# A change to a kernel

A Trainium2 kernel in raw Bass for eight cores. Each change is traced through the code before it is run; then its result is given, and at the end why.

## The inputs

From the reference program:

~~~python
kernel_name = 'mk_hybrid_d2_jaxref_r8_7bf472'
~~~

The reference program's inputs, by name, type and shape, before any split over the cores:

~~~text
L0_attn_a_hidden_states: float32 [4, 512, 256]
L0_attn_a_in_proj_w: float32 [512, 256]
L0_attn_a_gate_proj_w: float32 [512, 256]
L0_attn_a_out_proj_w: float32 [256, 512]
L0_attn_a_conv_weight: float32 [512, 4]
L0_attn_a_conv_bias: float32 [512]
L0_attn_a_dt_w: float32 [8, 64]
L0_attn_a_dt_b: float32 [8]
L0_attn_a_A_log: float32 [8, 64]
L0_attn_a_B: float32 [8, 64]
L0_attn_a_C: float32 [8, 64]
L0_attn_a_D: float32 [8, 64]
L0_attn_b_Wq: float32 [256, 256]
L0_attn_b_Wk: float32 [64, 256]
L0_attn_b_Wv: float32 [64, 256]
L0_attn_b_memory: float32 [64, 64]
L0_attn_b_memory_norm: float32 [64, 1]
L0_attn_b_memory_weight: float32 [1]
L0_ffn_SU_ug: float32 [256]
L0_ffn_SU_dp: float32 [1024]
L0_ffn_Wscale_ug: float32 [2048]
L0_ffn_Wscale_dp: float32 [256]
L0_ffn_W_up: float32 [1024, 256]
L0_ffn_W_gate: float32 [1024, 256]
L0_ffn_W_down: float32 [256, 1024]
L1_attn_a_W_c: float32 [256, 64]
L1_attn_a_b_c: float32 [64]
L1_attn_a_W_d: float32 [64, 768]
L1_attn_a_b_d: float32 [768]
L1_attn_a_W_o: float32 [256, 256]
L1_attn_a_b_o: float32 [256]
L1_attn_b_w_attn: float32 [256, 288]
L1_attn_b_w_out: float32 [256, 256]
L1_ffn_ln1_w: float32 [256]
L1_ffn_ln2_w: float32 [256]
L1_ffn_Wq: float32 [256, 256]
L1_ffn_Wk: float32 [256, 256]
L1_ffn_Wv: float32 [256, 256]
L1_ffn_Wo: float32 [256, 256]
L1_ffn_A: float32 [256, 16]
L1_ffn_B: float32 [16, 1024]
L1_ffn_W_in_base: float32 [1024, 256]
L1_ffn_W_up_base: float32 [1024, 256]
L1_ffn_W_down: float32 [256, 1024]
~~~

## The kernel

This version passes the check below. Parts that the changes do not touch are left out, as marked.

~~~python
from contextlib import ExitStack
import concourse.bass as bass
from concourse import mybir
P = 128
F32 = mybir.dt.float32
BF16 = mybir.dt.bfloat16
ALU = mybir.AluOpType
ACT = mybir.ActivationFunctionType
AX = mybir.AxisListType
CORES = 8
SEQS, T, D = 4, 512, 256
SHARERS = CORES // SEQS
TT = T // P
HALVES = 2
H = T // HALVES
HT = H // P
DK = D // P
INNER = 512
CT = INNER // P
TAPS = 4
# ... lines 21 to 25 left out
HEADS = 16
# ... lines 27 to 38 left out
MIXED = ["ssm", "ffn", "local", "ffn", "latent", "modulated", "shared", "modulated"]
LAST = len(MIXED) - 1
# ... lines 41 to 45 left out
    def next(self, key, by=1):
        self.count += by
        self.values[key] = self.count
        return self.sem, by
    def at(self, key):
        return self.sem, self.values.get(key, 1)
class Bank:
    def __init__(self, tensor, filled, act, dve):
        self.t, self.filled, self.act, self.dve = tensor, filled, act, dve
        self.fills = {"act": 0, "dve": 0}
        self.last = None
    def wait_free(self, pe):
        if self.last:
            pe.wait_ge((self.act if self.last == "act" else self.dve).sem, self.fills[self.last])
    def will_drain(self, engine):
        self.fills[engine] += 1
        self.last = engine
    def fill(self, key, engine):
        self.will_drain(engine)
        return self.filled.next(key)
# ... lines 66 to 70 left out
    kind = MIXED[l]
# ... lines 72 to 81 left out
    kind = MIXED[l]
# ... lines 83 to 121 left out
    return next((a, b) for a, b in SPANS if a <= n < b)
# ... lines 123 to 127 left out
def first_half_ahead():
    def parts(s, what, *names):
        return [(name, 2, s, what) for name in names or LEVELS]
    def early(a, b):
        return [("early", n) for n in range(a, b) if split(n)]
    return [("nT", 1, 0), ("hid", 1, 0, 0), ("nT", 1, 1), ("fold_down", 2), ("hid", 1, 0, 1), ("fold_down", 3), ("hid", 1, 0, 2),
            ("wo_a",), ("hid", 1, 0, 3), ("hid", 1, 1, 0), ("down", 1, 0), ("hid", 1, 1, 1), ("added", 1, 0), ("stats", 2, 0),
            ("norm", 2, 0), ("hid", 1, 1, 2), ("nT", 2, 0), ("projection", 2, 0, "k"), ("projection", 2, 0, "q"),
            *parts(0, "k", "rest"), *parts(0, "q", "rest"), ("hid", 1, 1, 3), *parts(0, "k", "second", "parted"),
            *parts(0, "q", "second", "parted"), ("values", 2, 0), *[("elu", 2, 0, i) for i in range(ELU_PARTS)],
            ("down", 1, 1), ("added", 1, 1), ("stats", 2, 1), *early(0, 1), ("norm", 2, 1), *early(1, 4), ("nT", 2, 1),
            ("projection", 2, 1, "k"), *early(4, 5), *parts(1, "k", "rest"), ("projection", 2, 1, "q"), *early(5, 6),
# ... lines 140 to 146 stand in the diff
    later = {}
    gaps = {}
    def spread_out(stages, a, b, weights=WORK):
        total = sum(weight(x, weights) for x in stages)
# ... lines 151 to 162 left out
    early, late2 = cut(2, 0, 3)
    spread_out(early, 2 * (FIRST[2, 1, 0] + 2), 2 * (FIRST[2, 1, 0] + 16))
    spread_out(onward(4, 0), 2 * (FIRST[4, 1, 0] + 2), 2 * (FIRST[5, 0, 0] - LEAD))
    early, late4 = cut(4, 1, 6)
    spread_out(early, 2 * (FIRST[5, 0, 0] + 2), 2 * (FIRST[5, 0, 0] + 14))
    between, late5 = cut(5, 0, 8)
    early, late5 = late5[:3], late5[3:]
# ... lines 170 to 172 left out
    after = {0: merged(late2, onward(2, 1), 7), 1: merged(late4, between, 0),
             2: merged(late5, onward(5, 1), 4),
             3: merged(late6, onward(6, 1), 4),
             4: [("hT", LAST, 0), ("rank", LAST, 0)] + hidden_stages(LAST, 0) + [("store",)]}
# ... lines 177 to 213 left out
    ring, drained = {}, [-3, -2, -1]
# ... lines 215 to 217 left out
        ring[key], drained[i] = i, until
    for n, stage in enumerate(PLAN):
        name, *args = stage
        m, at = rows_of(stage), 10 * n
# ... lines 222 to 255 left out
def build(nc, d, out, values):
    with ExitStack() as ctx:
# ... lines 258 to 279 left out
        conv_w = sb("conv_w", [P, CT, TAPS])
        ssm_vec = sb("ssm_vec", [P, 5, CT])
# ... lines 282 to 308 left out
        ssm_in, at = cut(small, 0, [P, DK, INNER])
        ssm_gate, at = cut(small, at, [P, DK, INNER])
        ssm_out, at = cut(small, at, [P, CT, D])
        loc_q, at = cut(small, at, [P, DK, D])
        loc_kv, at = cut(small, at, [P, DK, 2, 64])
        loc_mem, at = cut(small, at, [P, DK, 4 * 65])
        mod_qkv, at = cut(small, 0, [P, DK, 3 * D])
        mod_b, at = cut(small, at, [P, FF])
        lat_vb, at = cut(small, at, [P, D])
        lat_ob, at = cut(small, at, [P, D])
        sh_q, at = cut(wide[:, 0, :], 0, [P, DK, 2, D])
        sh_o, at = cut(wide[:, 0, :], at, [P, DK, D])
        sh_k, at = cut(wide[:, 0, :], at, [P, DK, 2, P])
        sh_v, at = cut(wide[:, 0, :], at, [P, DK, 16])
        sh_rot, at = cut(wide[:, 0, :], at, [P, 2, T])
        x_own, at = cut(wide[:, 0, :], at, [P, HT, D])
        nrm_own, at = cut(wide[:, 0, :], at, [P, HT, D])
        nT_own, at = cut(wide[:, 0, :], at, [P, DK, H])
        modT, at = cut(wide[:, 0, :], at, [RANK, H])
        rankT, at = cut(wide[:, 0, :], at, [P, HALVES, H])
        x = sb("x", [P, TT, D])
        nrm = sb("nrm", [P, TT, D])
        nT = sb("nT", [P, DK, T])
# ... lines 332 to 347 left out
        exact = sb("exact", [P, 2, T])
        rest = sb("rest", [P, 2, T])
        part = sb("part", [P, 4, 3, T], BF16)
        probs = sb("probs", [P, 2, 4, H])
# ... lines 352 to 355 left out
        oT = sb("oT", [P, 2, H])
        recip = sb("recip", [P, HT, 4])
        hT = sb("hT", [P, DK, T])
        rotated = hT[:, 0, :]
# ... lines 360 to 366 stand in the diff
        sa, at = cut(q_all, at, [P, 2, T])
        su, at = cut(q_all, at, [P, 2, T])
        comb, at = cut(q_all, at, [P, CT, T])
        ss = silu_g[:, 0, :]
# ... lines 371 to 374 left out
        stage_ug, at = cut(k_all, 0, [P, 2, DK * FF])
        stage_ug = stage_ug.rearrange("p w (k f) -> p w k f", k=DK)
        stage_down, at = cut(k_all, at, [P, FJ, D])
        stage_wo, at = cut(k_all, at, [P, DK, D])
        had, at = cut(k_all, at, [P, P])
        had_minus, at = cut(k_all, at, [P, P])
        ff_out, at = cut(k_all, at, [P, D])
# ... lines 382 to 388 stand in the diff
        ssm_w_in = signal("ssm_w_in")
        ssm_gate_in = signal("ssm_gate_in")
        late_in = signal("late_in")
# ... lines 392 to 394 left out
        vec_in = signal("vec_in")
        first_in = signal("first_in")
        fold_in = signal("fold_in")
# ... lines 398 to 425 left out
        conv_tap = signal("conv_tap")
        skipped = signal("skipped")
        zeros_set = signal("zeros_set")
        ssm_x = signal("ssm_x")
        ssm_dve = signal("ssm_dve")
# ... lines 431 to 444 left out
        def ring(*key):
            return single[RING[key]]
        def tiles(s):
            return slice(HT * s, HT * s + HT)
        def tokens(s):
            return slice(H * s, H * s + H)
# ... lines 451 to 470 left out
        def stack(engine, l, s, what, level):
# ... lines 472 to 482 left out
            for r, term in enumerate(TERMS8 if kind == "local" else TERMS16):
# ... lines 484 to 487 left out
                src = part[0:rows_in(l, what), n, level, 0:columns_in(l, what)]
                if what == "k" and kind in ("local", "shared"):
                    dst = keys_of(l)[rows, 0:8, tokens(s)]
                elif what == "k":
                    dst = keys_of(l)[rows, :, tokens(s)]
                elif kind == "local":
                    dst = q_pairs[s][rows, :, :]
                else:
                    dst = q_alone[s][rows, :, :]
                sig = pool_stacked if on_pool(s, what, level) else stacked[s][what]
                engine.dma_start(dst, src).then_inc(*sig.next(l, 16))
        def on_pool(s, what, level):
            return what == "k" and s == 1 and level in POOL_LEVELS
        def wait_stacked(engine, l, s, what):
# ... lines 502 to 508 stand in the diff
                def product(dst, pairs):
                    for i, (w, v) in enumerate(pairs):
                        last = nc.tensor.matmul(dst, w, v, start=i == 0, stop=i == len(pairs) - 1)
                    return last
                def to_channels(b, src, t0):
                    for c in range(DK):
                        for t in range(HT):
                            last = nc.tensor.transpose(by_half(b)[:, c, t * P:t * P + P],
                                                       src[:, t0 + t, c * P:c * P + P], ident[:, :])
                    return last
                def nT_(l, s):
# ... lines 520 to 527 left out
                    to_channels(b, nrm, HT * s).then_inc(*b.fill(("nT", l, s), "act"))
                def nT_own_():
                    b = ring("nT_own")
                    b.wait_free(pe)
                    pe.wait_ge(*own_ready.at(HALVES - 1))
                    to_channels(b, nrm_own, 0).then_inc(*b.fill("nT_own", "act"))
                def hT_(l, s):
# ... lines 535 to 538 left out
                    to_channels(b, heads_out, HT * s).then_inc(*b.fill(("hT", l, s), "act"))
                def latent_c(l, s):
                    b = ring("c", l, s)
                    pe.wait_ge(*resident.at("all"))
                    pe.wait_ge(*ring("nT", l, s).act.at(("nT", l, s)))
                    b.wait_free(pe)
                    product(b.t[:, 0:H], [(lat_c[:, k, :], nT[:, k, tokens(s)]) for k in range(DK)])\
                        .then_inc(*b.fill(("c", l, s), "dve"))
                def projection(l, s, what):
                    kind = MIXED[l]
                    if kind == "shared":
                        pe.wait_ge(*shared_in.at("all"))
                    if kind == "modulated":
                        pe.wait_ge(*scaled.at("all"))
                    own = l == LAST and what == "q"
                    src, cols = (nT_own, slice(0, H)) if own else (nT, tokens(s))
# ... lines 555 to 558 left out
                    else:
                        pe.wait_ge(*ring("nT", l, s).act.at(("nT", l, s)))
                    if kind == "local":
                        pe.wait_ge(*first_in.at("all"))
                    if kind == "shared":
# ... lines 564 to 569 left out
                        last.then_inc(*b.fill(("proj", l, s, what), "dve"))
# ... lines 571 to 573 left out
                    for c in range(DK):
                        o = (what == "k") * D + c * P
                        dst = by_half(b)[:, c, :]
# ... lines 577 to 587 left out
                def values_of(l, s):
# ... lines 589 to 591 left out
                    for t in range(HT):
                        ts = slice((HT * s + t) * P, (HT * s + t + 1) * P)
                        dst = by_half(b)[:, t, :]
# ... lines 595 to 630 left out
                def early_scores(m):
# ... lines 632 to 651 left out
                def scores(n):
# ... lines 653 to 672 left out
                    last.then_inc(*b.fill(("scores", n), "act"))
                def values_product(n):
# ... lines 675 to 685 left out
                    pe.wait_ge(*score[n % 2].act.at(("exp", n)))
# ... lines 687 to 693 left out
                def turn_out(q):
                    b = ring("turned", q)
                    b.wait_free(pe)
                    pe.wait_ge(*pv.act.at(q))
                    for t in range(HT):
                        last = nc.tensor.transpose(b.t[:, t * P:t * P + P], oT[:, q % 2, t * P:t * P + P], ident[:, :])
                    last.then_inc(*b.fill(("turned", q), "dve"))
                def out_product(l, s):
# ... lines 702 to 708 left out
                    last.then_inc(*b.fill(("out", l, s), "dve"))
                def mlp_input(l, s):
                    return (nT_own, slice(0, H)) if l == LAST else (nT, tokens(s))
                def rank(l, s):
                    src, cols = mlp_input(l, s)
# ... lines 714 to 716 left out
                    product(b.t[0:RANK, H:2 * H], [(mod_a[:, k, :], src[:, k, cols]) for k in range(DK)])
                    pe.wait_ge(*ring("hT", l, s).act.at(("hT", l, s)))
                    product(b.t[0:RANK, 0:H], [(mod_oa[:, k, :], hT[:, k, tokens(s)]) for k in range(DK)])\
                        .then_inc(*b.fill(("rank", l, s), "dve"))
                def hid(l, s, j):
                    kind = MIXED[l]
                    i = int(kind == "modulated")
                    src, cols = mlp_input(l, s)
                    if j == 0:
# ... lines 726 to 734 stand in the diff
                        o = slice((2 * j + c) * P, (2 * j + c + 1) * P)
                        ts = slice(c * H, c * H + H)
                        product(b.t[:, 1, ts], [(up_w[i][:, k, o], src[:, k, cols]) for k in range(DK)])
                    for c in range(2):
                        o = slice((2 * j + c) * P, (2 * j + c + 1) * P)
                        ts = slice(c * H, c * H + H)
                        for k in range(DK):
                            last = nc.tensor.matmul(b.t[:, 0, ts], gate_w[i][:, k, o], src[:, k, cols], start=k == 0,
                                                    stop=kind != "modulated" and k == DK - 1)
                        if kind == "modulated":
                            if j == 0 and c == 0:
                                pe.wait_ge(*ring("rank", l, s).dve.at(("rank", l, s)))
                            last = nc.tensor.matmul(b.t[:, 0, ts], mod_b[:, o], rankT[:, s, :], start=False, stop=True)
                    last.then_inc(*b.fill(("hid", l, s, j), "dve"))
                def down(l, s):
# ... lines 750 to 752 left out
                    if not i:
                        pe.wait_ge(*down_folded.at("down"))
                    for t in range(HT):
                        for j in range(FJ):
                            if t == 0 and j % 2 == 0:
                                pe.wait_ge(*score[HIDS[l, s, j // 2] % 2].dve.at(("hid", l, s, j // 2)))
                            last = nc.tensor.matmul(by_half(b)[:, t, :], hidden[s][:, j, t * P:t * P + P],
                                                    down_w[i][:, j, :], start=j == 0, stop=j == FJ - 1)
                    last.then_inc(*b.fill(("down", l, s), "dve"))
                def fold_wide(i):
                    w, k, n = folds[i]
                    b, cols = fold_bank(i), slice(n * T, n * T + T)
                    b.wait_free(pe)
                    product(b.t[:, :], [(had[:, :], stage_ug[:, w, 0, cols]),
                                        ((had, had_minus)[k][:, :], stage_ug[:, w, 1, cols])])\
                        .then_inc(*b.fill(("fold", i), "act"))
                def fold_down(i):
                    b = ring("fold_down", i)
                    b.wait_free(pe)
                    pe.wait_ge(*butterfly.at("down"))
                    nc.tensor.matmul(b.t[:, :], had[:, :], down_w[0][:, 2 * i:2 * i + 2, :].rearrange("p j d -> p (j d)"),
                                     start=True, stop=True).then_inc(*b.fill(("fold_down", i), "dve"))
                def wo_a():
                    b = ring("wo_a")
                    pe.wait_ge(*wo_in.at("all"))
                    b.wait_free(pe)
                    for k in range(DK):
# ... lines 780 to 800 stand in the diff
                    def to_dt(c):
                        b = single[0]
                        if c == 0:
                            b.wait_free(pe)
                        pe.wait_ge(*ssm_x.at(c))
                        last = nc.tensor.matmul(b.t[0:SSM_HEADS, :], dt_w[:, c, :], sx[:, c, :],
                                                start=c == 0, stop=c == CT - 1)
                        if c == CT - 1:
                            last.then_inc(*b.fill("dt", "dve"))
                    pe.wait_ge(*ssm_gate_in.at("all"))
# ... lines 811 to 826 stand in the diff
                    def to_heads(c):
                        b = single[1 + c % 2]
                        b.wait_free(pe)
                        nc.tensor.matmul(b.t[:, :], spread[:, c, :], dt8, start=True, stop=True)\
                            .then_inc(*b.fill(("dtc", c), "dve"))
                    def to_out(c):
                        if c == 0:
                            out_bank.wait_free(pe)
                        pe.wait_ge(*comb_ready.at(c))
                        for t in range(TT):
                            last = nc.tensor.matmul(out_bank.t[:, t // 2, t % 2 * D:t % 2 * D + D], comb[:, c, t * P:t * P + P],
                                                    ssm_out[:, c, :], start=c == 0 and t % 2 == 0, stop=c == CT - 1 and t % 2 == 1)
                            if c == CT - 1 and t % 2 == 1:
# ... lines 840 to 857 stand in the diff
                        m = rows_of(stage)
                        if name == "step" and real(args[0]):
                            scores(args[0])
                        if m is not None:
# ... lines 862 to 866 left out
                            values_product(n)
                    if peaks_at(stage) is not None:
                        turn_peaks(peaks_at(stage))
                    if turned_at(stage) is not None:
# ... lines 871 to 877 stand in the diff
            def _(dve):
                def link(ins):
                    ins.then_inc(*dve_link.next("link"))
# ... lines 881 to 884 left out
                def var(l, s):
# ... lines 886 to 889 left out
                    if l == 1:
                        b = score[0]
                        dve.wait_ge(*b.filled.at(("out", 0, s)))
# ... lines 893 to 906 left out
                def norm(l, s):
                    dve.wait_ge(*rstd_ready.at((l, s)))
                    if l:
                        dve.wait_ge(*ring("nT", l - 1, s).filled.at(("nT", l - 1, s)))
# ... lines 911 to 929 left out
                def rotate_shared(l, s, what):
# ... lines 931 to 937 left out
                    src = [b.t[:, k, 0:c].rearrange("p (c t) -> p c t", c=heads) for k in range(2)]
                    if i in rest_from:
                        dve.wait_ge(*part_ready.at(rest_from[i]))
                    dve.wait_ge(*shared_in.at("all"))
# ... lines 942 to 948 left out
                def left_over(l, s, what):
# ... lines 950 to 965 left out
                    if MIXED[l] == "latent":
                        for k in range(DK):
                            cols = slice(k * H, k * H + H)
# ... lines 969 to 978 left out
                def elu(l, s, i):
# ... lines 980 to 988 left out
                    elif i < ELU_PARTS - 1:
                        n = T // (ELU_PARTS - 3)
                        cols = slice((i - 2) * n, (i - 1) * n)
# ... lines 992 to 1037 left out
                def early_peaks_of(m):
# ... lines 1039 to 1043 left out
                def finish_quad(q):
# ... lines 1045 to 1056 left out
                    if kind == "local" and j == QUADS - 1:
                        cols = slice(g * P, g * P + P)
                        link(nc.vector.scalar_tensor_tensor(x[:, tiles(s), cols], heads_out[:, tiles(s), cols], mem_w[:, 1:2],
                                                            x[:, tiles(s), cols], ALU.mult, ALU.add))
                def add_out(l, s):
                    b = ring("out", l, s)
                    dve.wait_ge(*b.filled.at(("out", l, s)))
                    drain(b, nc.vector.tensor_tensor(x[:, tiles(s), :], x[:, tiles(s), :], by_half(b), ALU.add))
# ... lines 1065 to 1068 left out
                def rank(l, s):
                    b = ring("rank", l, s)
                    dve.wait_ge(*mod_done.at((l, s)))
                    dve.wait_ge(*rank_blank.at("rank"))
                    nc.vector.scalar_tensor_tensor(rankT[0:RANK, s, :], b.t[0:RANK, H:2 * H], 0.1, modT[:, :],
                                                   ALU.mult, ALU.mult).then_inc(*b.dve.next(("rank", l, s)))
                def hid(l, s, j):
# ... lines 1076 to 1078 left out
                    gate = silu_g[:, n % 2, :]
                    link(nc.vector.scalar_tensor_tensor(gate, gate, 1.0, b.t[:, 0, :], ALU.add, ALU.mult))
                    if MIXED[l] == "ffn":
# ... lines 1082 to 1086 left out
                        last.then_inc(*b.dve.next(("hid", l, s, j)))
                        return
                    nc.vector.scalar_tensor_tensor(hidden[s][:, 2 * j:2 * j + 2, :].rearrange("p j t -> p (j t)"),
                                                   b.t[:, 1, :], 0.5, gate, ALU.mult, ALU.mult)\
                        .then_inc(*b.dve.next(("hid", l, s, j)))
                def added(l, s):
                    b = ring("down", l, s)
                    dve.wait_ge(*b.filled.at(("down", l, s)))
                    dst = x_own[:, :, :] if l == LAST else x[:, tiles(s), :]
                    drain(b, nc.vector.tensor_tensor(dst, dst, by_half(b), ALU.add), ("down", l, s))
                def wo_a():
                    b = ring("wo_a")
                    dve.wait_ge(*b.filled.at("oa"))
                    drain(b, nc.vector.tensor_copy(mod_oa[:, :, :], b.t[:, 0:DK * RANK].rearrange("p (k r) -> p k r", k=DK)), "oa")
                    dve.wait_ge(*mod_in.at("all"))
# ... lines 1102 to 1104 left out
                def fold_down(i):
                    b = ring("fold_down", i)
                    dve.wait_ge(*b.filled.at(("fold_down", i)))
                    for j in range(2 * i, 2 * i + 2):
                        last = nc.vector.scalar_tensor_tensor(down_w[0][:, j, :], b.t[:, j % 2 * D:j % 2 * D + D],
                                                              ff_sign[:, DK + j:DK + j + 1], ff_out[:, :], ALU.mult, ALU.mult)
                    last.then_inc(*b.dve.next(("fold_down", i)))
                    dve.wait_ge(b.dve.sem, b.dve.count)
                    if i == 3:
                        pv.will_drain("dve")
                        dve.wait_ge(*pv.act.at(("fold", len(folds) - 1)))
                        nc.vector.memset(pv.t[:, :], 0.0).then_inc(*pv.dve.next("zeros"))
                        dve.wait_ge(*pv.dve.at("zeros"))
                        dve.wait_ge(*prep_act.at("memory"))
# ... lines 1119 to 1139 stand in the diff
                    b = single[0]
                    z, r, e, u = soft[:, 0, :], soft[:, 1, :], soft2[:, 0, :], soft2[:, 1, :]
                    dve.wait_ge(*b.filled.at("dt"))
                    link(nc.vector.tensor_scalar(r, b.t[0:SSM_HEADS, :], dt_b[:, :], 0.0, op0=ALU.add, op1=ALU.max))
                    nc.vector.scalar_tensor_tensor(z, r, -2.0, b.t[0:SSM_HEADS, :], ALU.mult, ALU.add).then_inc(*b.dve.next("dt"))
                    dve.wait_ge(*sign_in.at("all"))
                    nc.vector.tensor_scalar(ff_sign[:, 0:DK], ff_sign[:, 0:DK], 1.0 / 16, None, op0=ALU.mult)
                    nc.vector.tensor_scalar(ff_sign[:, DK:], ff_sign[:, DK:], 1.0 / 32, None, op0=ALU.mult)
                    nc.vector.tensor_scalar(had_minus[:, :], had[:, :], -1.0, None, op0=ALU.mult).then_inc(*ssm_dve.next("signs"))
                    dve.wait_ge(*ssm_act.at("e"))
                    nc.vector.tensor_scalar(u, e, 1.0, None, op0=ALU.add).then_inc(*ssm_dve.next("u"))
                    dve.wait_ge(*ssm_dve.at("u"))
# ... lines 1152 to 1154 left out
                    nc.vector.tensor_tensor(dt8, r, z, ALU.add).then_inc(*dt_ready.next(l))
                    dve.wait_ge(*dt_ready.at(l))
                    for c in range(CT):
                        b = single[1 + c % 2]
                        dve.wait_ge(*decays.at(c))
                        drain(b, nc.vector.scalar_tensor_tensor(su[:, c % 2, :], b.t[:, :], ssm_vec[:, 2, c:c + 1],
# ... lines 1161 to 1164 left out
                        link(nc.vector.scalar_tensor_tensor(y, ss, ssm_vec[:, 3, c:c + 1], y, ALU.mult, ALU.add))
                        dve.wait_ge(*score[c // 2].act.at(("gates", c // 2)))
                        nc.vector.scalar_tensor_tensor(y, sg[:, c, :], 1.0, y, ALU.add, ALU.mult).then_inc(*comb_ready.next(c))
                        dve.wait_ge(*comb_ready.at(c))
                    dve.wait_ge(*scale_in.at("all"))
                    link(nc.vector.tensor_scalar(ff_scale[:, 1, :], ff_scale[:, 1, :], 0.5, None, op0=ALU.mult))
                    link(nc.vector.tensor_tensor(ff_scale[:, 0, :], ff_scale[:, 0, :], ff_scale[:, 1, :], ALU.mult))
                stacked_from = {}
                rest_from = {}
# ... lines 1174 to 1180 stand in the diff
                    if m is not None:
                        row_peaks(m, 0)
                        row_peaks(m, 1)
                    if turned_at(stage) is not None:
# ... lines 1185 to 1188 left out
            def _(act):
                def evacuate(b, key, dst):
                    act.wait_ge(*b.filled.at(key))
                    nc.scalar.activation(dst, by_half(b), ACT.Copy).then_inc(*b.act.next(key))
                def first(l, s, what):
# ... lines 1194 to 1201 left out
                    act.wait_ge(*b.filled.at(("proj", l, s, what)))
                    if elu_input(l, what):
                        nc.scalar.activation(part[:, n, 0, :], b.t[:, :], ACT.Copy)
                        nc.scalar.activation(exact[:, s, :], b.t[:, :], ACT.Copy).then_inc(*b.act.next(("proj", l, s, what)))
                    elif kind == "latent":
                        for k in range(DK):
                            cols = slice(k * H, k * H + H)
                            last = nc.scalar.activation(part[:, n, 0, cols], b.t[:, cols], ACT.Identity,
                                                        bias=lat_db[:, i * DK + k:i * DK + k + 1])
# ... lines 1211 to 1219 left out
                def elu(l, s, i):
# ... lines 1221 to 1223 left out
                    nc.scalar.activation(sigma[:, :, :], sigma[:, :, :], ACT.Tanh, scale=0.5).then_inc(*sigma_act.next((l, s)))
                def values_of(l, s):
# ... lines 1226 to 1229 left out
                    act.wait_ge(*b.filled.at(("v", l, s)))
                    act.wait_ge(*ones_set.at("ones"))
                    vt, vs = by_half(b), values_at(l)[:, tiles(s), :, :]
                    if kind == "local":
                        dst, src = vs[:, :, 0:8, 0:8], vt[:, :, 0:64].rearrange("p t (h d) -> p t h d", h=8)
                    elif kind == "shared":
                        dst, src = vs[:, :, 0, 0:16], vt[:, :, 0:16]
                    else:
                        dst, src = vs[:, :, :, 0:16], vt.rearrange("p t (h d) -> p t h d", h=HEADS)
                    nc.scalar.activation(dst, src, ACT.Copy).then_inc(*b.act.next(("v", l, s)))
                def step(n):
# ... lines 1241 to 1243 left out
                    act.wait_ge(*b.filled.at(("scores", n)))
# ... lines 1245 to 1247 left out
                    nc.scalar.activation(probs[:, n % 2, :, q0:],
                                         b.t[:, :, :].rearrange("p a (b t) -> p (a b) t", b=2)[:, :, q0:], ACT.Exp,
                                         scale=(8.0 if MIXED[l] == "local" else 16.0) ** -0.5)\
                        .then_inc(*b.act.next(("exp", n)))
                def peaks_out(q):
                    b = ring("peaks", q)
                    act.wait_ge(*b.filled.at(("peaks", q)))
# ... lines 1255 to 1259 left out
                def out_quad(q):
                    l, s, g, j = QUAD_LIST[q]
                    act.wait_ge(*pv_done.at(4 * q + last_tile(l, s)))
                    if q >= 2:
                        act.wait_ge(*ring("turned", q - 2).filled.at(("turned", q - 2)))
                    nc.scalar.activation(oT[:, q % 2, :], pv.t[:, 0:H], ACT.Copy).then_inc(*pv.act.next(q))
                def hid(l, s, j):
                    n = HIDS[l, s, j]
                    b = score[n % 2]
                    act.wait_ge(*b.filled.at(("hid", l, s, j)))
                    if n >= 2:
                        before = [key for key, m in HIDS.items() if m == n - 2][0]
                        act.wait_ge(*b.dve.at(("hid", *before)))
                    if MIXED[l] == "ffn":
                        for c in range(2):
                            ts = slice(c * H, c * H + H)
                            last = nc.scalar.activation(silu_g[:, n % 2, ts], b.t[:, 0, ts], ACT.Tanh,
                                                        scale=ff_scale[:, 1, 2 * j + c:2 * j + c + 1])
                        last.then_inc(*silu_done.next(n))
                        return
                    nc.scalar.activation(silu_g[:, n % 2, :], b.t[:, 0, :], ACT.Tanh, scale=0.5).then_inc(*silu_done.next(n))
                def rank(l, s):
                    b = ring("rank", l, s)
                    act.wait_ge(*b.filled.at(("rank", l, s)))
                    nc.scalar.activation(modT[:, :], b.t[0:RANK, 0:H], ACT.Tanh).then_inc(*mod_done.next((l, s)))
                def fold_wide(i):
                    w, k, n = folds[i]
                    b = fold_bank(i)
# ... lines 1288 to 1305 stand in the diff
                            .then_inc(*skipped.next(c))
                    def gates(i):
                        b = score[i]
                        act.wait_ge(*b.filled.at(("gates", i)))
                        nc.scalar.activation(sg[:, 2 * i:2 * i + 2, :], b.t[:, :, :], ACT.Tanh, scale=0.5)\
                            .then_inc(*b.act.next(("gates", i)))
                    def decays_of(c):
                        b = single[1 + c % 2]
                        act.wait_ge(*b.filled.at(("dtc", c)))
                        if c >= 2:
# ... lines 1316 to 1333 stand in the diff
                    act.wait_ge(*single[0].dve.at("dt"))
                    nc.scalar.activation(e, z, ACT.Exp, bias=dt_b[:, :]).then_inc(*ssm_act.next("e"))
                    act.wait_ge(*ones_set.at("ones"))
                    nc.scalar.activation(blank[:, :], values_[0][:, 0, 0, 0:1], ACT.Ln).then_inc(*ssm_act.next("table"))
                    act.wait_ge(*ssm_act.at("table"))
                    act.wait_ge(*ssm_dve.at("u"))
                    nc.scalar.activation(z, u, ACT.Ln).then_inc(*ssm_act.next("ln"))
# ... lines 1341 to 1357 stand in the diff
                stages = {"nT": lambda l, s: evacuate(ring("nT", l, s), ("nT", l, s), nT[:, :, tokens(s)]),
# ... lines 1359 to 1365 stand in the diff
                        step(args[0])
                    if name == "step_on" and args[0] % 4 == 0 and in_span(args[0], args[0] - 1):
                        out_quad(args[0] // 4 - 1)
                    if name == "last_quad":
# ... lines 1370 to 1375 left out
            def _(pool):
# ... lines 1377 to 1413 left out
                def prepare():
                    pool.wait_ge(*down_in.at("all"))
                    src, dst = stage_down, down_w[0]
                    for bit in (1, 2, 4):
                        for d in range(2):
                            cols = slice(d * P, d * P + P)
                            a, b = (v[:, :, cols].rearrange("p (a two b) d -> p two a b d", two=2, b=bit) for v in (src, dst))
                            combine([a[:, 0], a[:, 1]], [b[:, 0], b[:, 1]], "down")
                        src, dst = dst, src
                def scale_mod(n):
                    wt, i = ((gate_w[1], 1), (up_w[1], 1), (mod_qkv, 0))[n // DK]
                    k = n % DK
                    pool.wait_ge(*(mod_in if i else small_in).at("all"))
                    alone(scaled, "all", nc.gpsimd.tensor_scalar, wt[:, k, :], wt[:, k, :], mod_ln[:, i, k:k + 1], None,
                          op0=ALU.mult)
# ... lines 1429 to 1567 left out
        "ssm_in": tiles(get(m, "in_proj_w").T), "ssm_gate": tiles(get(m, "gate_proj_w").T),
# ... lines 1569 to 1601 left out
    for core in range(CORES):
# ... lines 1603 to 1621 left out
~~~

## The check

Each version is built for the chip and then run in the instruction-level simulator with its race detector on. The run must end, and the outputs must be finite and agree with the reference within bounds. A version can fail by a data race, a semaphore race, a deadlock, NaN or inf, wrong values, a read of memory that it has not written, or a refusal by the build. The simulator fills memory that was never written with NaN and refuses most reads of bytes that still belong to an earlier tile. The race detector takes semaphore waits and drains, with what follows from them, as order. Queue order serves between TensorE's matmuls and transposes, except in the row-tile case below; on another engine it does not order a compute instruction's write after an earlier compute instruction's read, whatever the distance. It also counts as data races, when nothing orders them, two engines on one PSUM bank and 32-partition quadrant, reads included; two matmuls from different row tiles of one tiling mode into one bank and quadrant; and two Pool instructions in which different Q7 cores both read or both write the same 16 partitions, the cores being counted from each operand's start partition. A wait on an engine's compute instruction covers its earlier compute instructions. Most reads of SBUF or PSUM bytes last written under another tensor's name are refused, padding included.

## Change 1, to the kernel above

~~~diff
--- before.py
+++ after.py
@@ -140,7 +140,7 @@
             *parts(1, "k", "second", "parted"), ("memory", 2, 0), *early(6, 8), *parts(1, "q"), ("values", 2, 1)]
 def make_plan():
     plan = [(name, 0, s) for s in range(HALVES) for name in ("stats", "norm")]
-    plan += [("nT", 0, s) for s in range(HALVES)] + [("ssm", 0)]
+    plan += [(name, 0, s) for s in range(HALVES) for name in ("nT", "conv")] + [("ssm", 0)]
     plan += [(name, 1, s) for name in ("stats", "norm") for s in range(HALVES)]
     plan += [("fold_down", i) for i in range(HALVES)]
     plan += first_half_ahead()
@@ -360,7 +360,6 @@
         sigma = hT[:, 1, :].rearrange("p (c t) -> p c t", c=DK)
         spread = part[0:SSM_HEADS, :, :, :].rearrange("p a b t -> p (a b t)")[:, 0:2 * CT * P].bitcast(F32)
         spread = spread.rearrange("p (c t) -> p c t", c=CT)
-        conv = exact
         q_all = stacks[:, 0:2, :].rearrange("p a n -> p (a n)")
         sx, at = cut(q_all, 0, [P, CT, T])
         sg, at = cut(q_all, at, [P, CT, T])
@@ -382,7 +381,11 @@
         score = [bank(f"score{i}", [P, 2, T]) for i in range(2)]
         single = [bank(f"row{i}", [P, T]) for i in range(3)]
         pv = bank("pv", [P, T])
-        conv_banks = [(b, b.t[:, :]) for b in single] + [(score[1], score[1].t[:, 1, :])]
+        def conv_bank(s, c):
+            if s == 0:
+                return score[c // 2], score[c // 2].t[:, c % 2, 0:H]
+            b = [*single, pv][c]
+            return b, b.t[:, 0:H + TAPS - 1]
         def fold_bank(n):
             return (single[0], pv)[n % 2]
         x_in = [signal(f"x_in{s}") for s in range(HALVES)]
@@ -502,7 +505,7 @@
             engine.wait_ge(*stacked[s][what].at(l))
             if any(on_pool(s, what, level) for level in range(3)):
                 engine.wait_ge(*pool_stacked.at(l))
-        folds = [(w, k, n) for w in range(2) for k in range(DK) for n in range(2)]
+        folds = [(w, k, n) for n in range(2) for w in range(2) for k in range(DK)]
         with nc.Block() as block:
             @block.tensor
             def _(pe):
@@ -726,9 +729,10 @@
                         if kind == "modulated":
                             pe.wait_ge(*scaled.at("all"))
                         else:
-                            for u in range(len(folds) - 2, len(folds)):
-                                pe.wait_ge(*fold_bank(u).act.at(("fold", u)))
                             pe.wait_ge(*ring("nT", l, s).act.at(("nT", l, s)))
+                    if kind == "ffn":
+                        for u in range(4 * (j // 2) + 2, 4 * (j // 2) + 4):
+                            pe.wait_ge(*fold_bank(u).act.at(("fold", u)))
                     b = score[HIDS[l, s, j] % 2]
                     b.wait_free(pe)
                     for c in range(2):
@@ -780,21 +784,21 @@
                         last = product(b.t[:, k * RANK:k * RANK + RANK],
                                        [(stage_wo[:, k2, k * P:k * P + P], mod_a[:, k2, :]) for k2 in range(DK)])
                     last.then_inc(*b.fill("oa", "dve"))
+                def conv(l, s):
+                    if s == 0:
+                        pe.wait_ge(*ssm_w_in.at("all"))
+                    pe.wait_ge(*ring("nT", l, s).act.at(("nT", l, s)))
+                    cols = slice(s * (H - TAPS + 1), T if s else H)
+                    for c in range(CT):
+                        b, dst = conv_bank(s, c)
+                        if s:
+                            b.wait_free(pe)
+                        product(dst, [(ssm_in[:, k, c * P:c * P + P], nT[:, k, cols]) for k in range(DK)])\
+                            .then_inc(*b.fill(("conv", s, c), "dve"))
                 def ssm(l):
-                    pe.wait_ge(*ssm_w_in.at("all"))
-                    for s in range(HALVES):
-                        pe.wait_ge(*ring("nT", l, s).act.at(("nT", l, s)))
-                        for c in range(CT):
-                            b, dst = conv_banks[c]
-                            if s == 0:
-                                b.wait_free(pe)
-                            last = product(dst[:, tokens(s)], [(ssm_in[:, k, c * P:c * P + P], nT[:, k, tokens(s)]) for k in range(DK)])
-                            if s == HALVES - 1:
-                                last.then_inc(*b.fill(("ssm_x", c), "dve"))
                     def gate(c):
                         b = score[c // 2]
-                        if c != 2:
-                            b.wait_free(pe)
+                        b.wait_free(pe)
                         last = product(b.t[:, c % 2, :], [(ssm_gate[:, k, c * P:c * P + P], nT[:, k, :]) for k in range(DK)])
                         if c % 2:
                             last.then_inc(*b.fill(("gates", c // 2), "act"))
@@ -811,16 +815,12 @@
                     gate(0)
                     pe.wait_ge(*vec_in.at("vec"))
                     to_dt(0)
-                    gate(1)
                     to_dt(1)
-                    gate(2)
                     to_dt(2)
                     to_dt(3)
+                    gate(1)
+                    gate(2)
                     gate(3)
-                    pe.wait_ge(*fold_in.at("all"))
-                    pe.wait_ge(*ssm_dve.at("signs"))
-                    fold_wide(0)
-                    fold_wide(1)
                     pe.wait_ge(*late_in.at("all"))
                     pe.wait_ge(*dt_ready.at(l))
                     out_bank = score[0]
@@ -840,18 +840,20 @@
                                 last.then_inc(*out_bank.fill(("out", l, t // 2), "dve"))
                     to_heads(0)
                     to_heads(1)
+                    pe.wait_ge(*fold_in.at("all"))
+                    pe.wait_ge(*ssm_dve.at("signs"))
+                    fold_wide(0)
+                    to_heads(2)
+                    fold_wide(1)
+                    to_heads(3)
+                    to_out(0)
                     fold_wide(2)
+                    to_out(1)
                     fold_wide(3)
-                    to_heads(2)
-                    to_out(0)
-                    fold_wide(4)
-                    to_heads(3)
-                    to_out(1)
-                    fold_wide(5)
                     to_out(2)
                     to_out(3)
-                    fold_wide(6)
-                    fold_wide(7)
+                    for u in range(4, len(folds)):
+                        fold_wide(u)
                 for stage in PLAN:
                     name, *args = stage
                     if name in ("ahead", "step"):
@@ -871,7 +873,7 @@
                         turn_out(turned_at(stage))
                     stages = {"ssm": ssm, "nT": nT_, "nT_own": nT_own_, "c": latent_c, "projection": projection,
                               "values": values_of, "memory": memory, "hT": hT_, "out": out_product, "rank": rank,
-                              "hid": hid, "down": down, "early": early_scores, "fold_down": fold_down, "wo_a": wo_a}
+                              "hid": hid, "down": down, "early": early_scores, "fold_down": fold_down, "wo_a": wo_a, "conv": conv}
                     if name in stages:
                         stages[name](*args)
             @block.vector
@@ -1119,21 +1121,26 @@
                         link(nc.vector.tensor_scalar(mem_w[:, 0:1], mem_w[:, 0:1], 0.5, 0.5, op0=ALU.mult, op1=ALU.add))
                         nc.vector.tensor_scalar(mem_w[:, 1:2], mem_w[:, 0:1], -1.0, 1.0, op0=ALU.mult, op1=ALU.add)\
                             .then_inc(*down_folded.next("down"))
-                def ssm(l):
-                    dve.wait_ge(*vec_in.at("vec"))
-                    nc.vector.tensor_scalar(ssm_vec[:, 3:5, :], ssm_vec[:, 3:5, :], 0.5, None, op0=ALU.mult)\
-                        .then_inc(*ssm_dve.next("halved"))
+                def conv(l, s):
+                    if s == 0:
+                        dve.wait_ge(*vec_in.at("vec"))
+                        nc.vector.tensor_scalar(ssm_vec[:, 3:5, :], ssm_vec[:, 3:5, :], 0.5, None, op0=ALU.mult)\
+                            .then_inc(*ssm_dve.next("halved"))
                     for c in range(CT):
-                        dve.wait_ge(*conv_tap.at(c))
-                        b, v = conv_banks[c]
-                        y = conv[:, c % 2, :]
+                        dve.wait_ge(*conv_tap.at((s, c)))
+                        b, v = conv_bank(s, c)
+                        y = sx[:, c, tokens(s)]
                         for k in range(TAPS - 2, -1, -1):
                             d = TAPS - 1 - k
-                            last = nc.vector.scalar_tensor_tensor(y[:, d:], v[:, 0:T - d], conv_w[:, c, k:k + 1], y[:, d:],
-                                                                  ALU.mult, ALU.add)
+                            if s == 0:
+                                dst, src = y[:, d:], v[:, 0:H - d]
+                            else:
+                                dst, src = y, v[:, TAPS - 1 - d:TAPS - 1 - d + H]
+                            last = nc.vector.scalar_tensor_tensor(dst, src, conv_w[:, c, k:k + 1], dst, ALU.mult, ALU.add)
                             if k:
                                 link(last)
-                        last.then_inc(*b.dve.next(("ssm_x", c)))
+                        last.then_inc(*b.dve.next(("conv", s, c)))
+                def ssm(l):
                     dve.wait_ge(*prep_act.at("decay"))
                     nc.vector.tensor_scalar(decay[:, :], decay[:, :], -1.0, None, op0=ALU.mult)\
                         .then_inc(*ssm_dve.next("decay"))
@@ -1174,7 +1181,7 @@
                 stages = {"stats": var, "norm": norm, "rms": rms_norm, "ssm": ssm, "c": rotate, "projection": rotate_shared,
                           "rest": left_over, "parted": third, "values": latent_values, "remembered": memory_add,
                           "out": add_out, "rank": rank, "hid": hid, "added": added, "elu": elu,
-                          "early": early_peaks_of, "fold_down": fold_down, "wo_a": wo_a}
+                          "early": early_peaks_of, "fold_down": fold_down, "wo_a": wo_a, "conv": conv}
                 for stage in PLAN:
                     name, *args = stage
                     m = rows_of(stage)
@@ -1288,18 +1295,21 @@
                     act.wait_ge(*b.filled.at(("fold", i)))
                     nc.scalar.activation((up_w, gate_w)[w][0][:, k, n * T:n * T + T], b.t[:, :], ACT.Identity,
                                          scale=ff_sign[:, k:k + 1]).then_inc(*b.act.next(("fold", i)))
+                def tap(s, c):
+                    b, v = conv_bank(s, c)
+                    act.wait_ge(*b.filled.at(("conv", s, c)))
+                    nc.scalar.activation(sx[:, c, tokens(s)], v[:, s * (TAPS - 1):], ACT.Identity, bias=ssm_vec[:, 0, c:c + 1],
+                                         scale=conv_w[:, c, TAPS - 1:TAPS]).then_inc(*conv_tap.next((s, c)))
+                def conv(l, s):
+                    if s == 0:
+                        act.wait_ge(*vec_in.at("vec"))
+                        for c in range(CT):
+                            tap(s, c)
                 def ssm(l):
-                    act.wait_ge(*vec_in.at("vec"))
-                    def tap(c):
-                        b, v = conv_banks[c]
-                        act.wait_ge(*b.filled.at(("ssm_x", c)))
-                        if c >= 2:
-                            act.wait_ge(*ssm_x.at(c - 2))
-                        nc.scalar.activation(conv[:, c % 2, :], v, ACT.Identity, bias=ssm_vec[:, 0, c:c + 1],
-                                             scale=conv_w[:, c, TAPS - 1:TAPS]).then_inc(*conv_tap.next(c))
                     def to_x(c):
-                        act.wait_ge(*conv_banks[c][0].dve.at(("ssm_x", c)))
-                        nc.scalar.activation(sx[:, c, :], conv[:, c % 2, :], ACT.Silu).then_inc(*ssm_x.next(c))
+                        for s in range(HALVES):
+                            act.wait_ge(*conv_bank(s, c)[0].dve.at(("conv", s, c)))
+                        nc.scalar.activation(sx[:, c, :], sx[:, c, :], ACT.Silu).then_inc(*ssm_x.next(c))
                     def skip(c):
                         act.wait_ge(*ssm_x.at(c))
                         nc.scalar.activation(comb[:, c, :], sx[:, c, :], ACT.Identity, scale=ssm_vec[:, 4, c:c + 1])\
@@ -1316,18 +1326,16 @@
                             act.wait_ge(*comb_ready.at(c - 2))
                         nc.scalar.activation(sa[:, c % 2, :], b.t[:, :], ACT.Exp, scale=decay[:, c:c + 1])\
                             .then_inc(*decays.next(c))
-                    tap(0)
-                    tap(1)
+                    tap(1, 0)
+                    tap(1, 1)
+                    tap(1, 2)
                     to_x(0)
-                    tap(2)
+                    tap(1, 3)
+                    to_x(1)
                     act.wait_ge(*ssm_dve.at("halved"))
                     skip(0)
-                    to_x(1)
-                    tap(3)
+                    to_x(2)
                     skip(1)
-                    to_x(2)
-                    gates(0)
-                    skip(2)
                     to_x(3)
                     nc.scalar.activation(decay[:, :], ssm_vec[:, 1, :], ACT.Exp).then_inc(*prep_act.next("decay"))
                     z, e, u = soft[:, 0, :], soft2[:, 0, :], soft2[:, 1, :]
@@ -1341,17 +1349,19 @@
                     act.wait_ge(*ssm_dve.at("decay"))
                     act.wait_ge(*sign_in.at("all"))
                     nc.scalar.activation(mem_w[:, 0:1], mem_w[:, 0:1], ACT.Tanh, scale=0.5).then_inc(*prep_act.next("memory"))
+                    gates(0)
+                    skip(2)
                     decays_of(0)
                     decays_of(1)
                     skip(3)
                     act.wait_ge(*ssm_dve.at("signs"))
                     fold_wide(0)
-                    fold_wide(1)
                     gates(1)
                     decays_of(2)
+                    fold_wide(1)
+                    decays_of(3)
                     fold_wide(2)
                     fold_wide(3)
-                    decays_of(3)
                     for i in range(4, len(folds)):
                         fold_wide(i)
                 stacked_from = {}
@@ -1359,7 +1369,7 @@
                           "nT_own": lambda: evacuate(ring("nT_own"), "nT_own", nT_own[:, :, :]),
                           "hT": lambda l, s: evacuate(ring("hT", l, s), ("hT", l, s), hT[:, :, tokens(s)]),
                           "ssm": ssm, "projection": first, "second": second, "elu": elu, "values": values_of,
-                          "rank": rank, "hid": hid}
+                          "rank": rank, "hid": hid, "conv": conv}
                 for stage in PLAN:
                     name, *args = stage
                     if name == "step" and real(args[0]):
~~~

### Trace

1. Hunks, in order.
 - `make_plan`: the stages become nT0, conv0, nT1, conv1, ssm.
 - The alias `conv = exact` goes; the convolution now accumulates in `sx`, cut from `q_all`.
 - `conv_bank(s, c)`: half 0 uses `score[c // 2]`, bank c % 2, 256 columns; half 1 uses `single[0..2]` and `pv`, 259 columns.
 - `folds` is reordered with n outermost.
 - `hid` (PE): fold waits move to every ffn j, two folds each.
 - PE: new `conv`; `gate` always waits free; gates, dt, heads, folds and out products are re-ordered; the fold_in and signs waits move.
 - Dispatch tables gain "conv".
 - DVE: new `conv` by half; `ssm` loses its convolution loop.
 - ACT: `tap(s, c)`, `conv`, in-place `to_x`, and a new issue order.

2. Convolution arithmetic. For s = 0, `cols = slice(0, 256)`. For s = 1, `slice(s * (H - TAPS + 1), T)` is 253:512, which is 259 columns, matching `b.t[:, 0:H + TAPS - 1]`. ACT's tap reads `v[:, s * (TAPS - 1):]`: 256 columns from 0, or 256 columns from 3, where bank column 3 is token 256. DVE has k = 2, 1, 0, so d = 1, 2, 3. Half 0 adds `v[:, 0:H - d]` into `y[:, d:]`, lengths 255, 254, 253. Half 1 reads from 3 - d, i.e. 2, 1, 0; column 3 - d + i is token 256 + i - d. At i = 0, d = 3 that is token 253, which the product wrote. The boundary history is right and every element read was written.

3. Can PE's half 1 read `nT` too early? Columns 253 to 255 belong to half 0. PE's conv(0) waited for `ring("nT", l, 0).act`, and conv(1) waits for the half 1 key. Both evacuations are therefore complete.

4. PSUM for half 0. `score` is [P, 2, T] fp32, so each c % 2 index is its own 2 KiB bank. c = 0..3 uses four different banks. No `wait_free` is issued at s = 0, but the stages ahead of it, the statistics, norm and nT, use none of the score banks in printed lines: nT goes through `ring`, which indexes `single`. DVE reads a bank only after `conv_tap.at((s, c))`, hence after ACT's read. Thus no two engines meet on one bank.

5. PSUM for half 1. `single[i].wait_free` waits for ACT if nT used that bank; an unused one has `last` None. `pv` has had no fill. After conv(1), each of the four has one "dve" fill and one DVE increment from `last.then_inc(*b.dve.next(("conv", s, c)))`. `to_dt(0)` waits `single[0]` DVE >= 1, and `to_heads(0)`, `to_heads(1)` wait on `single[1]`, `single[2]`. fold_wide(1) waits `pv.dve` >= 1. Later `pv.will_drain("dve")` makes 2, and the "zeros" increment makes 2. The counts agree.

6. Score counts. conv(0) gives each score bank pair two DVE fills and two increments. `gate(0)` waits `score[0]` DVE >= 2, `gate(1)` repeats that harmless wait, since only odd c calls `fill`. `gate(2)` waits `score[1]` DVE >= 2. DVE's last read follows ACT's tap, so ACT is covered as well. `to_out(0)` then waits for ACT's gates(0).

7. The accumulator moved into `sx`: is there an unordered access? ACT tap writes `sx[:, c, tokens(s)]`; DVE waits on it. DVE's k steps are joined by `link`; the last signals the bank. The Trainium skill warns that a same-engine DVE read-after-write needs a semaphore; the body of `link` after `ins.then_inc` is left out, but it is the same helper on the same chain as before. `to_x` waits both halves' DVE signals, then rewrites the row in place in one ACTIVATE at equal addresses. PE's `to_dt` waits `ssm_x`; DVE's later use waits `decays`, later on ACT. Closed.
 The freed `exact` is a separate tensor. Could a later read have relied on its old full write? The printed writer, `exact[:, s, :]`, fills a full half before use; other readers are left out.

8. Deadlock at the start. ACT: nT0, taps (0,0..3), nT1, then ssm. PE: nT0, conv0, nT1, conv1. Taps (0,c) need only conv0 and the `vec_in` loads; nT1 on PE needs no tap. DVE conv(0) needs taps (0,c), conv(1) taps (1,c). ACT issues taps (1,0), (1,1), (1,2), then `to_x(0)`, which needs DVE (1,0), already fed; then tap (1,3). No cycle here. "halved" is signalled in DVE conv(0), ahead of ACT's `skip(0)`.

9. The middle of ssm. PE `to_dt(3)` needs `ssm_x` 3, which ACT reaches without any gate. DVE gets dt, gives z, then signs; ACT gives e, table, ln; DVE gives `dt_ready`. ACT then takes gates(0), which PE fills after `to_dt(3)` with no dependency on `dt_ready`.
 ACT's decays_of(0), (1) need `to_heads(0)`, `to_heads(1)`, issued before the folds. ACT fold 0 needs PE fold 0, next on PE. PE `to_heads(2)` needs DVE's su for c = 0, which needs decays(0). ACT gates(1) is ready since PE gate(3). decays_of(2) needs dtc 2 and comb_ready(0); comb_ready(0) needs skip(0) and gates(0), both earlier.

10. The end of ssm. PE fold 1, `to_heads(3)` (needs su 1), `to_out(0)`, fold 2 (needs ACT fold 0), `to_out(1)`, fold 3 (needs ACT fold 1, behind decays_of(2)). ACT decays_of(3) needs dtc 3 and comb_ready(1), both available without fold 3. DVE c = 2 needs skip(2) and gates(1); c = 3 needs skip(3) and decays(3). `to_out(2)`, `to_out(3)` follow, then folds 4..7, each waiting two folds back. ACT drains them in order 2..7, so there is no cycle.

11. Fold order. Folds 0..3 are n = 0 with (w, k) = (0,0), (0,1), (1,0), (1,1); folds 4..7 are n = 1. `hid` j reads columns 256j to 256j + 255: j = 0, 1 are n = 0; j = 2, 3 are n = 1. Waits: j = 0, 1 give u = 2, 3; j = 2, 3 give u = 6, 7. u = 3 is ACT's fourth fold and covers the earlier three. DVE's memset of `pv` still waits for fold 7. PE's `j == 0` nT wait remains.

12. Weaker fold wait at hid 0: does it expose `stage_ug`? All PE fold products precede any hid on PE's queue, and a wait on a later PE instruction covers them. ACT's drain of n = 1 writes `up_w`/`gate_w`, guarded in step 11.

13. Operands: one PSUM input per DVE instruction, fp32 offsets element-aligned, 259 columns within one bank. Consumers of "conv" in `rows_of` and the ring planner, and DMA waits that might have used the old "ssm_x" bank keys, are left out.

14. Forecast: the printed lines show no fault. The riskiest new access is the in-place `sx` accumulation rewritten by `to_x`; `act.wait_ge(*conv_bank(s, c)[0].dve.at(("conv", s, c)))` over both halves closes it. Residual doubt rests on unseen waits and on readers of `exact`. A pass is expected.

Verdict before the run: it passes the check (chance of passing: 83 in 100).

### Result

The version passed the check. It also gave the right result on a Trainium2 chip.

## Why change 1 passed

A near version failed with a data race:

~~~text
PsumBankConflict: PSUM bank conflict (core 0): Activation READ(score1) and the earlier PE WRITE(score1) both use PSUM bank 2, partitions 0-31, and nothing orders them: the earlier instruction is PE instruction #11 and engine Activation is only synchronized with PE instructions through #9.
Prior Instruction I-67 :  PE Matmult out=[dt.float32@score1_set+256:[[1024, 128], [1, 256]]] in=[dt.float32@nT_set+512:[[1024, 128], [1, 256]], dt.float32@small_set+640:[[4490, 128], [1, 128]]] start_tensor_calc=False stop_tensor_calc=True tile_size=(128, 128) tile_position=(0, 0)  update:S[score1_filled]++1
[cut]
~~~

From that version to this one:

~~~diff
--- before.py
+++ after.py
@@ -384,5 +384,5 @@
         def conv_bank(s, c):
             if s == 0:
-                return score[1], score[1].t[:, c // 2, c % 2 * H:c % 2 * H + H]
+                return score[c // 2], score[c // 2].t[:, c % 2, 0:H]
             b = [*single, pv][c]
             return b, b.t[:, 0:H + TAPS - 1]
~~~

The place most easily broken is the first-half convolution. PE's `conv` signals after each `c` and goes on, while ACT's `tap(0, c)` and then DVE's taps read the earlier product straight from PSUM. Nothing makes the product for c + 1 wait for those readers: at s = 0 there is no `wait_free`. The version is safe only because `return score[c // 2], score[c // 2].t[:, c % 2, 0:H]` gives c = 0..3 four different 2 KiB banks.

The near version returned `score[1].t[:, c // 2, c % 2 * H:c % 2 * H + H]`, so c = 0 and c = 1 were the two halves of one bank. The message's write, `score1_set+256` with `small_set+640` (512 + 128, so k = 1, c = 1), is the last matmul of the c = 1 product, PE #11. ACT was synchronized only through #9, the last matmul of c = 0. The message does not print the ACT instruction, but it is `tap(0, 0)`: `tap(0, 1)` waits for the signal of #11 itself, and the later taps wait for later products.

The rule is in the message and in the Trainium skill's PSUM page: two engines on one bank and quadrant collide even at disjoint columns. The old kernel was kept safe by its `conv_banks`, one bank per c.

The trace in hindsight. The forecast was right. Step 4 decided it: "c = 0..3 uses four different banks", with DVE reading only after ACT's tap. It holds: c // 2 and c % 2 give `score[0]` twice and `score[1]` twice, each at its own index. Step 14 ranked the in-place `sx` accumulation as the riskiest access, whereas the near failure lay in the bank layout of step 4. Step 7 rested on the left-out body of `link` and left-out readers of `exact`; step 4 rested on the left-out lines of `nT_`, step 5 on the left-out `ring` plan and step 13 on left-out consumers. The pass settles these for the checker's run, and the chip's output was right.

To carry over. When a product is split into pieces that are signalled one by one and read by another engine while TensorE goes on, check that successive pieces lie in different PSUM banks or different 32-partition quadrants, or wait for the reader; disjoint columns of one bank and quadrant do not suffice.
